# A change to a kernel

A Trainium2 kernel in raw Bass. Each change is traced through the code before it is run; then its result is given, and at the end why.

## The inputs

From the reference program:

~~~python
kernel_name = 'mk_prb_d1_jaxref_r8_3a9162'
~~~

The reference program's inputs, by name, type and shape:

~~~text
L0_attn_x: float32 [8, 512, 128]
L0_attn_norm_w: float32 [128]
L0_attn_in_proj_w: float32 [512, 128]
L0_attn_conv_w: float32 [256, 1, 4]
L0_attn_conv_b: float32 [256]
L0_attn_x_proj_w: float32 [40, 256]
L0_attn_dt_proj_w: float32 [256, 8]
L0_attn_dt_proj_b: float32 [256]
L0_attn_A_log: float32 [256, 16]
L0_attn_D_param: float32 [256]
L0_attn_out_proj_w: float32 [128, 256]
L0_ffn_w_router: float32 [8, 128]
L0_ffn_w_gate: float32 [8, 128, 352]
L0_ffn_w_up: float32 [8, 128, 352]
L0_ffn_w_down: float32 [8, 352, 128]
~~~

## The kernel

This version passes the check below. Parts that the changes do not touch are left out, as marked.

~~~python
import numpy as np
import concourse.bass as bass
from concourse import mybir
from contextlib import ExitStack
FP32 = mybir.dt.float32
FP16 = mybir.dt.float16
ALU = mybir.AluOpType
ACT = mybir.ActivationFunctionType
AX = mybir.AxisListType
def build(nc, x, norm_w, w_in, conv_w, conv_b, x_proj, dt_proj, dt_b, a_log, d_par, w_out,
          w_router, w_gu, w_dn, ident, rank8, before, tri, lanes, lanes16, xn_rows, y_slots, b_rows, out):
    P = 128
    NB, T, H = 8, 512, 128
    HW = H + 2
    TT = T // P
    NT = NB * TT
    NH = 2
    C = NH * P
    S = 16
    K = conv_w.shape[0]
    R = dt_proj.shape[0]
    E, F = w_gu.shape[0], w_gu.shape[2] // 2
    NF = 3
    FS = F // NF
    FW = F - (NF - 1) * FS
    FN = [FS] * (NF - 1) + [FW]
    NJ = 72
    assert NJ * P >= 2 * NT * P + E * (P - 1)
    CH = 4
    NXS = 5
    NW = 4
# ... lines 32 to 34 left out
    RMS_EPS = float(np.finfo(np.float32).eps)
# ... lines 36 to 40 left out
    with ctx:
# ... lines 42 to 46 left out
        rank_sb = sb("rank_sb", [P, E])
# ... lines 48 to 59 left out
        wr_sb = sb("wr_sb", [P, E])
# ... lines 61 to 70 left out
        lanes_sb = sb("lanes_sb", [1, NJ])
        lanes16_sb = sb("lanes16_sb", [P, (P + NJ) * NG8 + NT], FP16)
        before_sb = sb("before_sb", [P, P])
        tri_sb = sb("tri_sb", [P, 2, NT * E + E])
        one_sb = sb("one_sb", [P, 1])
        totc = sb("totc", [P, 2])
        stat = sb("stat", [P, NT, 6])
        which = sb("which", [P, NJ])
# ... lines 79 to 84 left out
        sel = sb("sel", [P, NT, E])
        tiles = sb("tiles", [P, E])
        ends = [sb(f"ends{i}", [P, 2 * E]) for i in range(2)]
        base = sb("base", [P, E])
# ... lines 89 to 94 left out
        hi_val = [sb(f"hi_val{i}", [P, NJ, NG8], FP16) for i in range(NSLOT)]
        src = sb("src", [P, NJ], mybir.dt.int32)
        slot = sb("slot", [P, 2, NT], mybir.dt.int32)
        tsum = sb("tsum", [1, NJ])
        texp = sb("texp", [1, NJ], mybir.dt.int32)
# ... lines 100 to 134 left out
        part_of = lambda i: wgu_sb[i // 2][:, (i % 2) * NT * E:(i % 2 + 1) * NT * E].rearrange("p (n e) -> p n e", e=E)
        lg, key, oh1, oh2 = [part_of(i) for i in range(4)]
        rank = wgu_sb[2][:, 0:NT * E].rearrange("p (n e) -> p n e", e=E)
        count = wgu_sb[2][:, NT * E:NT * E + E]
        tkey = wgu_sb[0][0:1, 0:NJ * E].rearrange("p (j e) -> p j e", e=E)
        red4 = wgu_sb[1][:, 512:512 + NT * 4].rearrange("p (n e) -> p n e", e=4)
        red2 = wgu_sb[1][:, 640:640 + NT * 2].rearrange("p (n e) -> p n e", e=2)
        tred4 = wgu_sb[1][0:1, 0:NJ * 4].rearrange("p (j e) -> p j e", e=4)
        tred2 = wgu_sb[1][0:1, 288:288 + NJ * 2].rearrange("p (j e) -> p j e", e=2)
        lane128 = lanes16_sb[:, 0:P * NG8].rearrange("p (l n) -> p l n", n=NG8)
        lane72 = lanes16_sb[:, P * NG8:(P + NJ) * NG8].rearrange("p (l n) -> p l n", n=NG8)
        val = lanes16_sb[:, (P + NJ) * NG8:(P + NJ) * NG8 + NT]
# ... lines 147 to 151 left out
        second, wts = st_flat[:, 0:NJ], st_flat[:, NJ:2 * NJ]
        assert NH * C == T and K == TT
        bank = [ctx.enter_context(nc.psum_tensor(f"bank{i}", [P, 512], FP32)) for i in range(8)]
        DBU = bank[0:2]
        XD = bank[5]
        HT = [bank[2 + q][:, :].rearrange("p (a c) -> p a c", a=2) for q in range(2)]
        YB = bank[2:4]
        FB = bank[4:6]
        GB, UB = bank[6], bank[7]
        DAB2, DAB3 = (bank[0], bank[1]), (bank[0], bank[1], bank[5])
        XHB, LGB, MAP = bank[6], bank[7], bank[6]
        z_bank = lambda b: FB[0] if b else UB
        names = """in_taps in_first in_late in_rest sp_relu sp_one c_own0 c_own1 c_own2 c_own3 in_x0 in_x1 in_x2 in_x3 w_in0 w_in1 w_in2 w_in3 w_scaled ones rk_mm xs_in0 xs_in1
                   xs_in2 xs_in3 xs_in4 wt_set which_rdy wt_rdy xn_o0 xn_o1 xt_mm xt_rdy th_rdy ga_rdy hid_rdy dn_mm ys_rdy ys_out0 ys_out1 first0
                   first1 first2 first3 first4 first5 first6 first7 both0 both1 both2 both3 both4 both5 both6 both7 part_mm comb dbuT_a sp_corr a_ready stats_bn st rms_rt xn_w xh_w
                   xh_pe xhT_c lgmm oh_out rt top_rdy sel_rdy tot_mm tot_out rk_out slot_rdy texp_rdy lohi_rdy lo_rdy hi_set hi_rdy map_mm src_rdy
                   exp_rt x_pad acc_w g_mm u_mm bct_rdy dbu_p row_mm dbu_0 b_st b_in0 b_in1 c_in0 c_in1
                   br_mm dbu_rdy da_rdy h_rdy p_rdy acc_mm y_out dd_rdy xc_mm x_th x_half u_rdy v_mm
# ... lines 170 to 176 left out
        assert len(SLOTS) == NJ
# ... lines 178 to 239 left out
        def _(sp):
# ... lines 241 to 244 left out
            for dst, src_of in ((dtw_sb, dt_proj), (wr_sb[:, :], w_router), (xp_sb[:, :, :], x_proj),
                                (a_sb[:, :, :], a_log), (rank_sb[:, :], rank8), (before_sb[:, :], before), (tri_sb[:, :, :], tri),
                                (lanes_sb[:, :], lanes), (lanes16_sb[:, :], lanes16), (d_sb[:, :], d_par), (wo_sb[:, :, :], w_out)):
                sp.dma_start(dst, src_of).then_inc(s["in_rest"], 16)
            def rows_kept(i):
                sp.wait_ge(s["xn_w"], (i + 1) * NT // 2)
# ... lines 251 to 257 left out
            def weights(j):
                wait(sp, "dn_mm", j - NW + 1)
                i = j % NW
                e = sp.value_load(texp[0:1, bass.ds(j, 1)], min_val=0, max_val=E - 1)
# ... lines 262 to 268 left out
            def rows_in(b, c):
# ... lines 270 to 273 left out
                sp.dma_start(b_ring[c % 2], b_rows[bass.ds(b * 2 * S + c * CH, CH), :].rearrange("(a s) t -> a (s t)", a=1).to_broadcast([P, CH * T])).then_inc(s[f"b_in{c % 2}"], 16)
            def spread_rows(dst, row, n):
                src_of = b_rows[bass.ds(row, n), :].rearrange("(a s) t -> a (s t)", a=1).to_broadcast([P, n * T])
# ... lines 277 to 285 left out
            def step(b, k):
# ... lines 287 to 302 left out
                if j is not None:
                    store(j)
                    if j + NW < NJ:
# ... lines 306 to 322 left out
            sp.wait_ge(s["texp_rdy"], 1)
# ... lines 324 to 344 left out
        def correct(eng, ops, b, hf):
            eng.wait_ge(s["sp_corr"], b)
            eng.wait_ge(s["sp_sum"], 2 * b + hf + 1)
            ops.tensor_tensor(sp_m[:, hf, :], sp_m[:, hf, :], sp_e[:, hf, :], ALU.subtract).then_inc(s["sp_rem"], 1)
# ... lines 349 to 353 left out
        def softplus(eng, ops, b, q, halves=(0, 1)):
            eng.wait_ge(s["sp_ln"], b + 2)
            wait(eng, "da_rdy", 2 * S * (b - 1))
            if b == 1:
                eng.wait_ge(s["p_rdy"], 8)
            for hf in halves:
                eng.wait_ge(s["sp_rem"], 2 * b + hf + 1)
                ops.tensor_tensor(delta[q][:, hf, :], sp_d[:, hf, :], sp_m[:, hf, :], ALU.add).then_inc(s["delta_rdy"], 1)
        def input_scale(eng, ops, b, q, halves=(0, 1)):
            if b == 2:
                eng.wait_ge(s["dut_mm"], 2)
            for hf in halves:
                eng.wait_ge(s["delta_rdy"], 2 * b + hf + 1)
                ops.tensor_tensor(du[q][:, hf, :], delta[q][:, hf, :], u_sb[b % 3][:, hf, :], ALU.mult).then_inc(s["du_rdy"], 1)
        @block.scalar
        def _(act):
            for dst, src_of in ((win_sb[:, :], w_in), (nw_sb[:, :], norm_w), (id_sb[:, :], ident)):
                act.dma_start(dst, src_of).then_inc(s["in_first"], 16)
            for dst, src_of in ((cb_sb[:, :], conv_b), (dtb_sb[:, :], dt_b)):
                act.dma_start(dst, src_of).then_inc(s["in_late"], 16)
            def root(n, sl):
                act.wait_ge(s["st"], n)
                nc.scalar.activation(both[1][:, :, sl], both[0][:, :, sl], ACT.Sqrt).then_inc(s["rms_rt"], 1)
            def xh_out(b):
                act.wait_ge(s["xh_pe"], b + 1)
# ... lines 379 to 385 stand in the diff
            def spread_choices():
                act.wait_ge(s["top_rdy"], 1)
                nc.scalar.activation(p2[:, :], kk[:, :], ACT.Exp).then_inc(s["exp_rt"], 1)
            root(ST_ROOT, slice(0, TT))
            xh_out(0)
            def decay(n):
                b, k = n // S, n % S
                i = IN_SBUF.index(n)
                for hf in range(NH):
                    if i >= ND:
                        act.wait_ge(s["h_rdy"], 2 * IN_SBUF[i - ND] + hf + 1)
                    if k == 0:
                        act.wait_ge(s["delta_rdy"], 2 * b + hf + 1)
                    nc.scalar.activation(da_of(n)[:, hf, :], delta[b % 2][:, hf, :], ACT.Exp,
                                         scale=a_sb[:, hf, k:k + 1]).then_inc(s["da_rdy"], 1)
            def decay_bank(n, hf):
                b, k = n // S, n % S
                m = 2 * k + hf
                wait(act, "p_rdy", freed(b, m))
# ... lines 405 to 410 left out
            def scaled(n):
# ... lines 412 to 416 left out
                    act.wait_ge(s["dbu_rdy"], 2 * turned_before(n - 1))
                else:
                    act.wait_ge(s["h_rdy"], 2 * (n - 1))
                    if b:
                        act.wait_ge(s["dut_rdy"], 2 * (b - 4))
                for t in range(TT):
                    last = nc.scalar.activation(dbuT[k % 2][:, t, :], duT[:, t, :], ACT.Copy,
                                                scale=bc_sb[q][:, t, k:k + 1])
                last.then_inc(s["dbuT_a"], 1)
            def input_turned(i):
                if i == 1:
                    act.wait_ge(s["o_rdy"], 5)
                for c in range(2):
                    act.wait_ge(s["dut_mm"], 2 * i + c + 1)
                    at = bank[2 + c] if i == 0 else FB[1 - c]
                    nc.scalar.activation(duT[:, 2 * c:2 * c + 2, :], at[:, :].rearrange("p (a c) -> p a c", a=2),
                                         ACT.Copy).then_inc(s["dut_rdy"], 1)
            def step0(k):
                if k + 2 < S:
# ... lines 436 to 441 stand in the diff
                    decay_bank(S, 0)
                if k == 3:
                    half_tanh(1, 1)
                if b_turn(k) is not None:
                    xh_out(b_turn(k))
                if k == 6:
                    rows(1)
                if k in (7, 8):
                    magnitudes(1, k - 7)
                    vanishing(1, k - 7)
                if k == 8:
                    totals_out()
# ... lines 454 to 465 stand in the diff
                more = b < NB - 1
                if b < 6:
                    decay_bank(g, 1)
                elif b == 6:
                    if k == 0:
                        decay_bank(g, 1)
                        y_evac(b - 1)
                        input_turned(1)
                    if k + 1 < S and g + 1 not in BY_PE:
                        decay_bank(g + 1, 0)
                elif k == 0:
                    decay(g + 1)
                if k == 0 and b != 6:
                    y_evac(b - 1)
                if b == NB - 1 and k == TURNED + 2:
                    y_evac(b)
                if b == 7:
                    if k + 2 < S:
                        decay(g + 2)
# ... lines 485 to 517 left out
            def early(b, k):
# ... lines 519 to 526 left out
                if k in (TANH0, 14) and b + 2 < NB:
                    half_tanh(b + 2, k // 14)
# ... lines 529 to 537 left out
            def z_gate(b, k):
# ... lines 539 to 542 left out
                if 0 < b < 6:
# ... lines 544 to 548 left out
                    nc.scalar.activation(du_t[:, hf, :], z_bank(b)[:, :], ACT.Copy)
# ... lines 550 to 553 left out
            def projected(b):
                act.wait_ge(s["o_mm"], b + 1)
                act.wait_ge(s["z_rdy"], 2 * b + 3)
                nc.scalar.activation(du_t[:, 1, :], FB[0][:, :], ACT.Copy).then_inc(s["o_ev"], 1)
            def y_evac(b):
                last = (b + 1) * S if b < NB - 1 else (NB - 1) * S + TURNED + 1
                for i in range(2):
                    wait(act, "acc_mm", 2 * last - 1 + i)
                    at = y_sb if b < NB - 1 else y_end
                    nc.scalar.activation(at[:, 2 * i:2 * i + 2, :], HT[i], ACT.Copy).then_inc(s["y_out"], 1)
            def slots_out(j):
                act.wait_ge(s["xt_mm"], j + 1)
                wait(act, "u_mm", j - 1)
                nc.scalar.activation(xT[j % 2][:, :], XD[:, 0:P], ACT.Copy).then_inc(s["xt_rdy"], 1)
# ... lines 568 to 576 left out
            def out_out(j):
# ... lines 578 to 580 left out
                nc.scalar.activation(ys[j % 2][:, :], XD[:, P:P + H], ACT.Copy, scale=wts[:, j:j + 1]).then_inc(s["ys_rdy"], 1)
            def silu(c, hf):
# ... lines 583 to 585 left out
                nc.scalar.activation(u_sb[c % 3][:, hf, :], FB[hf][:, :], ACT.Silu,
                                     bias=cb_sb[:, hf:hf + 1]).then_inc(s["u_rdy"], 1)
            def half_tanh(c, hf):
                act.wait_ge(s["xc_mm"], 2 * c + hf + 1)
                wait(act, "du_rdy", 2 * (c - 2))
                if c == 2:
                    act.wait_ge(s["p_rdy"], 16)
                at = u_sb[c % 3][:, hf, :]
                nc.scalar.activation(at, FB[0][:, :], ACT.Tanh, scale=0.5,
                                     bias=cbh_sb[:, hf:hf + 1]).then_inc(s["x_th"], 1)
                act.wait_ge(s["x_th"], 2 * (c - 1) + hf + 1)
                nc.scalar.activation(at, at, ACT.Identity, scale=0.5, bias=sign_sb[:, 2:3]).then_inc(s["x_half"], 1)
            def rows(c):
                act.wait_ge(s["br_mm"], c + 1)
                wait(act, "b_st", 16 * c)
                nc.scalar.activation(bct, FB[0][0:2 * S + R, :], ACT.Copy).then_inc(s["bct_rdy"], 1)
# ... lines 602 to 621 left out
            def columns(c):
                act.wait_ge(s["bc_mm"], 1 + max(c - 5, 0))
                nc.scalar.activation(bc_sb[c % 2][:, :, :], FB[c in (0, 6)][:, :].rearrange("p (t c) -> p t c", t=TT)[:, :, 0:2 * S],
                                     ACT.Copy).then_inc(s["bc_rdy"], 1)
# ... lines 626 to 639 left out
            nc.scalar.activation(cbh_sb[:, :], cb_sb[:, :], ACT.Copy, scale=0.5)
            act.wait_ge(s["a_ready"], 1)
            nc.scalar.activation(a_sb[:, :, :], a_sb[:, :, :], ACT.Copy, scale=-1.0).then_inc(s["a_ready"], 1)
# ... lines 643 to 648 left out
            half_tanh(1, 0)
# ... lines 650 to 659 left out
        def _(pool):
            with nc.allow_non_contiguous_dma(reason="taps over all partitions"):
                pool.dma_start(cw_sb[:, :, :].rearrange("p k c -> p (k c)"),
                               conv_w.rearrange("(a k) c -> a (k c)", a=1).to_broadcast([P, K * C])).then_inc(s["in_taps"], 16)
            nc.gpsimd.memset(xhT[:, :, 0:K - 1], 0.0).then_inc(s["x_pad"], 1)
            nc.gpsimd.memset(bct_full[:, :], 0.0).then_inc(s["x_pad"], 1)
            nc.gpsimd.memset(one_sb[:, :], 1.0).then_inc(s["ones"], 1)
            for i, v in enumerate((1.0, -1.0, 0.5)):
                nc.gpsimd.memset(sign_sb[:, i:i + 1], v).then_inc(s["ones"], 1)
            for i in range(2):
                nc.gpsimd.memset(ends[i][:, 0:E], 0.0).then_inc(s["ones"], 1)
            pool.wait_ge(s["in_first"], FIRST)
            pool.wait_ge(s["in_taps"], 16)
            nc.gpsimd.tensor_scalar(wk_sb[:, 0, :], win_sb[:, 0:C], nw_sb[:, 0:1], 1.0, ALU.mult, ALU.mult).then_inc(s["w_scaled"], 1)
            pool.wait_ge(s["w_scaled"], 1)
            for k in range(K - 1, -1, -1):
                nc.gpsimd.tensor_tensor(wk_sb[:, k, :], wk_sb[:, 0, :], cw_sb[:, k, :], ALU.mult).then_inc(s["w_scaled"], 1)
            nc.gpsimd.tensor_scalar(wz_sb[:, :], win_sb[:, C:2 * C], nw_sb[:, 0:1], 1.0, ALU.mult, ALU.mult).then_inc(s["w_scaled"], 1)
            def normal(n0, n1):
                for n in range(n0, n1):
                    nc.gpsimd.tensor_scalar(xn_all[:, n, 0:H], x_sb[:, n, :], mean[:, n:n + 1], rstd[:, n:n + 1],
                                            ALU.subtract, ALU.mult).then_inc(s["xn_w"], 1)
            pool.wait_ge(s["st"], ST_NORM)
            normal(0, TT)
            pool.wait_ge(s["st"], 2 * ST_NORM)
            normal(TT, NT)
            pool.wait_ge(s["in_rest"], REST)
# ... lines 687 to 695 stand in the diff
            def rt(ins):
                cnt[0] += 1
                ins.then_inc(s["rt"], 1)
                pool.wait_ge(s["rt"], cnt[0])
            def tree(dst, v, t4, t2, op):
                rt(nc.gpsimd.tensor_tensor(t4, v[:, :, 0:4], v[:, :, 4:8], op))
                rt(nc.gpsimd.tensor_tensor(t2, t4[:, :, 0:2], t4[:, :, 2:4], op))
                rt(nc.gpsimd.tensor_tensor(dst, t2[:, :, 0], t2[:, :, 1], op))
            pool.wait_ge(s["oh_out"], 1)
            nc.gpsimd.tensor_tensor(sel[:, :, :], oh1, oh2, ALU.add).then_inc(s["sel_rdy"], 1)
            rt(nc.gpsimd.tensor_tensor(kk[:, :], m2[:, :], m1[:, :], ALU.subtract))
            nc.gpsimd.tensor_tensor(kk[:, :], kk[:, :], irms[:, :], ALU.mult).then_inc(s["top_rdy"], 1)
            for hf in range(NH):
                raise_sum(pool, nc.gpsimd, 1, hf)
            pool.wait_ge(s["rk_out"], 1)
            pool.wait_ge(s["ones"], 6)
            e0, e1 = [v[:, E:] for v in ends]
            rt(nc.gpsimd.tensor_scalar(tiles[:, :], count, 63.5, 1.0 / P, ALU.add, ALU.mult))
            rt(nc.gpsimd.tensor_scalar(tiles[:, :], tiles[:, :], MAGIC, 0.0, ALU.add, ALU.add))
            rt(nc.gpsimd.tensor_scalar(tiles[:, :], tiles[:, :], -MAGIC, 0.0, ALU.add, ALU.add))
            rt(nc.gpsimd.tensor_copy(e0, tiles[:, :]))
            rt(nc.gpsimd.tensor_tensor(e1, e0, ends[0][:, E - 1:2 * E - 1], ALU.add))
            rt(nc.gpsimd.tensor_tensor(e0, e1, ends[1][:, E - 2:2 * E - 2], ALU.add))
            rt(nc.gpsimd.tensor_tensor(e1, e0, ends[0][:, E - 4:2 * E - 4], ALU.add))
            rt(nc.gpsimd.tensor_tensor(base[:, :], e1, tiles[:, :], ALU.subtract))
            rt(nc.gpsimd.tensor_scalar(base[:, :], base[:, :], float(P), 0.0, ALU.mult, ALU.add))
            rt(nc.gpsimd.tensor_tensor(rank, rank, base[:, :].unsqueeze(1).to_broadcast([P, NT, E]), ALU.add))
            for c, oh in enumerate((oh1, oh2)):
                rt(nc.gpsimd.tensor_tensor(key, oh, rank, ALU.mult))
                tree(slotf[:, c * NT:(c + 1) * NT], key, red4, red2, ALU.add)
            nc.gpsimd.tensor_copy(slot[:, :, :].rearrange("p c n -> p (c n)"), slotf[:, :]).then_inc(s["slot_rdy"], 1)
            rt(nc.gpsimd.tensor_scalar(hi[:, :], slotf[:, :], -63.5, 1.0 / P, ALU.add, ALU.mult))
            rt(nc.gpsimd.tensor_scalar(hi[:, :], hi[:, :], MAGIC, 0.0, ALU.add, ALU.add))
            rt(nc.gpsimd.tensor_scalar(hi[:, :], hi[:, :], -MAGIC, 0.0, ALU.add, ALU.add))
# ... lines 730 to 744 stand in the diff
                nc.gpsimd.indirect_dma_start(xs[i][:, :], None, xn_rows,
                                             bass.IndirectOffsetOnAxis(ap=src[:, j:j + 1], axis=0)).then_inc(s[f"xs_in{i}"], 16)
            def scaled(n):
                b, k = n // S, n % S
                if k == 0:
                    pool.wait_ge(s["du_rdy"], 2 * b + 2)
                c = k // CH
                if k % CH == 0 or n - 1 not in BY_POOL:
# ... lines 753 to 758 stand in the diff
                                        b_ring[c % 2][:, k % CH, :].unsqueeze(1).to_broadcast([P, NH, T]),
                                        ALU.mult).then_inc(s["dbu_p"], 1)
            def step(b, k):
                g = b * S + k
                if g + 1 in BY_POOL:
                    scaled(g + 1)
                j = tile(g)
                if j is not None and j + NXS - 1 < NJ:
                    load(j + NXS - 1)
                if b < NB - 1:
                    front(b + 1, (b + 1) % 2, k)
                if 0 < b < 6:
                    if k in (6, 9):
                        gate_z(b, k == 9)
                    if k == S - 2:
                        residual(b - 1)
            def gate_z(b, i):
                hf = 1 - i
                pool.wait_ge(s["z_one"], 2 * b - 1 + i)
                nc.gpsimd.tensor_tensor(zs_sb[:, hf, :], zs_sb[:, hf, :], du_t[:, hf, :], ALU.mult).then_inc(s["z_rdy"], 1)
# ... lines 779 to 782 left out
            def front(b, q, k):
# ... lines 784 to 787 left out
                if k in DELTA_AT[b - 1]:
                    softplus(pool, nc.gpsimd, b, q, (DELTA_AT[b - 1].index(k),))
# ... lines 790 to 821 left out
            for b in range(1, NB):
                for k in range(S):
# ... lines 824 to 826 left out
                    if b == 5 and k == S - 2:
                        wait(pool, "ys_out0", 16 * NJ // 2)
                        wait(pool, "ys_out1", 16 * NJ // 2)
# ... lines 830 to 833 left out
        def _(dve):
# ... lines 835 to 843 left out
            def norms(n0, n1, roots):
# ... lines 845 to 850 left out
                st(nc.vector.tensor_tensor(a, me, mo, ALU.subtract))
                st(nc.vector.tensor_tensor(var, stat[:, sl, 2], stat[:, sl, 5], ALU.add))
                st(nc.vector.scalar_tensor_tensor(a, a, 0.25, a, ALU.mult, ALU.mult))
                st(nc.vector.scalar_tensor_tensor(var, var, 1.0 / H, a, ALU.mult, ALU.add))
                st(nc.vector.tensor_scalar(both[0][:, 0, sl], var, LN_EPS, None, ALU.add))
                st(nc.vector.tensor_scalar(both[0][:, 1, sl], var, 1.0 + RMS_EPS, LN_EPS * RMS_EPS, ALU.mult, ALU.add))
                assert cnt[0] == begun + ST_ROOT
                st(nc.vector.tensor_tensor(mean[:, sl], me, mo, ALU.add))
                st(nc.vector.tensor_scalar(mean[:, sl], mean[:, sl], 0.5, None, ALU.mult))
                dve.wait_ge(s["rms_rt"], roots)
                st(nc.vector.reciprocal(inv, root))
                st(nc.vector.tensor_tensor(b, inv, inv, ALU.mult))
                st(nc.vector.tensor_tensor(b, b, under, ALU.mult))
                st(nc.vector.tensor_scalar(b, b, -0.5, 1.5, ALU.mult, ALU.add))
                st(nc.vector.tensor_tensor(inv, inv, b, ALU.mult))
                assert cnt[0] == begun + ST_NORM
            def rows_normed(n0, n1):
                for n in range(n0, n1):
                    nc.vector.tensor_scalar(xh_all[:, n, :], x_sb[:, n, :], mean[:, n:n + 1], sxh[:, n:n + 1],
                                            ALU.subtract, ALU.mult).then_inc(s["xh_w"], 1)
            def choices():
                bcast = lambda v: v[:, :].unsqueeze(2).to_broadcast([P, NT, E])
                ranks = rank_sb[:, :].unsqueeze(1).to_broadcast([P, NT, E])
                dve.wait_ge(s["in_rest"], REST)
                dve.wait_ge(s["lgmm"], NT)
                st(nc.vector.tensor_copy(lg, LGB[:, 0:NT * E].rearrange("p (n e) -> p n e", e=E)))
                for m, oh in ((m1, oh1), (m2, oh2)):
                    st(nc.vector.tensor_reduce(m[:, :], lg, AX.X, ALU.max))
                    st(nc.vector.tensor_tensor(key, lg, bcast(m), ALU.is_equal))
                    st(nc.vector.tensor_tensor(key, key, ranks, ALU.mult))
                    st(nc.vector.tensor_reduce(kk[:, :], key, AX.X, ALU.max))
                    last = nc.vector.tensor_tensor(oh, bcast(kk), ranks, ALU.is_equal)
                    if m is m1:
                        st(last)
                        st(nc.vector.scalar_tensor_tensor(lg, oh, -3.0e38, lg, ALU.mult, ALU.add))
                last.then_inc(s["oh_out"], 1)
            def weights():
# ... lines 888 to 890 left out
                st(nc.vector.tensor_tensor(p2[:, :], p2[:, :], p1[:, :], ALU.mult))
                st(nc.vector.tensor_tensor(p2[:, :], p2[:, :], p1[:, :], ALU.subtract))
                for i, p in enumerate((p1, p2)):
                    nc.vector.tensor_scalar(xn_all[:, :, H + i], p[:, :], 0.5, None, ALU.mult).then_inc(s["wt_set"], 1)
            def one_hots(g):
                n0, v0, i = g * NG8, g % (NT // NG8) * NG8, g % NSLOT
                spread = lambda v, n: v.unsqueeze(1).to_broadcast([P, n, NG8])
# ... lines 898 to 902 left out
                nc.vector.tensor_tensor(hi_val[i][:, :, :], lane72, spread(hi16[:, n0:n0 + NG8], NJ), ALU.is_equal).then_inc(s["hi_set"], 1)
                dve.wait_ge(s["hi_set"], g + 1)
                nc.vector.tensor_tensor(hi_val[i][:, :, :], hi_val[i][:, :, :], spread(val[:, v0:v0 + NG8], NJ), ALU.mult).then_inc(s["hi_rdy"], 1)
            def sources():
                dve.wait_ge(s["map_mm"], 2 * NT)
                st(nc.vector.tensor_copy(second, MAP[:, NJ:2 * NJ]))
                st(nc.vector.tensor_tensor(which[:, :], MAP[:, 0:NJ], second, ALU.add))
                st(nc.vector.tensor_scalar(wts, which[:, :], 0.0, None, ALU.is_gt))
                nc.vector.scalar_tensor_tensor(src[:, 0:NJ], which[:, :], 2048.0, wts, ALU.add, ALU.subtract).then_inc(s["src_rdy"], 1)
# ... lines 912 to 920 left out
            def scan(b, k, hf):
# ... lines 922 to 937 left out
                nc.vector.tensor_tensor_scan(at, da_of(n)[:, hf, :] if n in IN_SBUF else at, inp, 0.0,
                                             ALU.mult, ALU.add).then_inc(s["h_rdy"], 1)
            def product(b, k, hf):
# ... lines 941 to 952 left out
                nc.vector.tensor_tensor(h_sb[k % 2][:, hf, :], bank_of(b, 2 * k + hf)[:, :], row, ALU.mult).then_inc(s["p_rdy"], 1)
            def gate(b):
# ... lines 955 to 957 left out
                for hf in range(NH):
                    nc.vector.tensor_tensor(g_sb[:, hf, :], zs_sb[:, hf, :], YB[hf][:, :], ALU.mult).then_inc(s["g_rdy"], 1)
            def unit(c, hf):
                dve.wait_ge(s["x_half"], 2 * (c - 1) + hf + 1)
                at = u_sb[c % 3][:, hf, :]
                nc.vector.scalar_tensor_tensor(at, FB[0][:, :], cb_sb[:, hf:hf + 1], at,
                                               ALU.add, ALU.mult).then_inc(s["u_rdy"], 1)
# ... lines 965 to 969 left out
            def first_product(j):
                dve.wait_ge(s["th_rdy"], j + 1)
                wait(dve, "hid_rdy", j)
                nc.vector.scalar_tensor_tensor(ga[:, :], th[:, :], 1.0, GB[0:FW, 0:NF * P], ALU.add, ALU.mult).then_inc(s["ga_rdy"], 1)
            def second_product(j):
# ... lines 975 to 977 left out
                nc.vector.tensor_tensor(hid[j % 2][:, :], ga[:, :], UB[0:FW, 0:NF * P], ALU.mult).then_inc(s["hid_rdy"], 1)
            def combine(b):
                dve.wait_ge(s["part_mm"], b + 2)
                dve.wait_ge(s["o_rdy"], b + 1)
                a_b = acc[:, b * TT:(b + 1) * TT, :]
                nc.vector.tensor_tensor(a_b, (GB, UB)[(b + 1) % 2][:, :].rearrange("p (t c) -> p t c", t=TT), a_b,
                                        ALU.add).then_inc(s["comb"], 1)
            def step0(k):
                scan(0, k, 0)
                scan(0, k, 1)
                product(0, k, 0)
                product(0, k, 1)
                if k == 0:
                    unit(1, 0)
                if k in LATE_ROWS:
                    rows_normed(*LATE_ROWS[k])
                if k == 5:
                    st(nc.vector.reciprocal(irms[:, :], sxh))
                    st(nc.vector.tensor_tensor(irms[:, :], irms[:, :], rstd, ALU.mult))
                if k == 4:
# ... lines 998 to 1011 stand in the diff
                if b >= 6:
                    scan(b, k, 1)
                if j is not None:
                    first_product(j)
                product(b, k, 0)
                if b < 6:
                    scan(b, k, 1)
                if j is not None:
                    second_product(j)
                product(b, k, 1)
                if k == 0:
                    gate(b - 1)
                if b == 1 and k == 0:
                    sources()
                if b > 5 and k == PROJECT_AT[b] + 1:
                    store(b - 1, GB)
                if b == 7 and k in z_step(b):
                    z_gate(b, k)
                elif b == 6 and k - 1 in z_step(b):
                    z_gate(b, k - 1)
                if k in (UNIT0, 14) and b + 2 < NB:
                    unit(b + 2, k // 14)
                if b * S + k in COMBINE_AT:
                    combine(COMBINE_AT[b * S + k])
            def z_gate(b, k):
# ... lines 1037 to 1039 left out
                nc.vector.scalar_tensor_tensor(zs_sb[:, hf, :], zs_sb[:, hf, :], 1.0, z_bank(b)[:, :], ALU.add,
                                               ALU.mult).then_inc(s["z_rdy"], 1)
# ... lines 1042 to 1047 left out
            def lost(hf):
                dve.wait_ge(s["sp_one"], hf + 1)
                nc.vector.scalar_tensor_tensor(sp_y[:, hf, :], sp_d[:, hf, :], -1.0, sp_y[:, hf, :],
                                               ALU.add, ALU.subtract).then_inc(s["sp_sum"], 1)
            def regained(hf):
                dve.wait_ge(s["sp_sum"], hf + 1)
                dve.wait_ge(s["sp_relu"], hf + 1)
                nc.vector.tensor_tensor(sp_m[:, hf, :], sp_m[:, hf, :], sp_y[:, hf, :], ALU.subtract).then_inc(s["sp_rem"], 1)
# ... lines 1056 to 1059 left out
            def first_input(hf):
                dve.wait_ge(s["du_rdy"], hf + 1)
                nc.vector.tensor_tensor(dbu[0][:, hf, :], du[0][:, hf, :], bank[0][:, :], ALU.mult).then_inc(s["dbu_0"], 1)
# ... lines 1063 to 1084 left out
            for hf in range(NH):
                wait(dve, "acc_mm", 2 * S * (b + 1) - 1 + hf)
                dve.wait_ge(s["z_rdy"], 2 * b + 2)
                nc.vector.tensor_tensor(g_sb[:, hf, :], zs_sb[:, hf, :], YB[hf][:, :], ALU.mult).then_inc(s["g_rdy"], 1)
# ... lines 1089 to 1093 left out
        @block.tensor
        def _(pe):
            MM = nc.tensor.matmul
            wk_flat = wk_sb[:, :, :].rearrange("p k c -> p (k c)")
            def keep(at, start=True):
                MM(at, id_sb[:, :], wk_flat[:, 0:at.shape[1]], start=start, stop=True, skip_group_check=True)
            def xh_turn(b):
                if b > 0:
                    pe.wait_ge(s["xhT_c"], b)
                for t in range(TT):
                    pe.wait_ge(s["xh_w"], b * TT + t + 1)
                    last = nc.tensor.transpose(XHB[:, t * P:(t + 1) * P], xh_all[:, b * TT + t, :], id_sb[:, :])
                last.then_inc(s["xh_pe"], 1)
            def logits(b):
                pe.wait_ge(s["xhT_c"], b + 1)
                for t in range(TT):
                    MM(LGB[:, (b * TT + t) * E:(b * TT + t + 1) * E], xhT[:, b, K - 1 + t * P:K - 1 + (t + 1) * P], wr_sb[:, :],
                       start=True, stop=True).then_inc(s["lgmm"], 1)
            def totals():
# ... lines 1113 to 1124 stand in the diff
                    last = MM(LGB[:, NT * E:NT * E + E], col(i), tri_sb[:, i, NT * E:], start=(i == 0), stop=(i == 1))
                last.then_inc(s["rk_mm"], 1)
            def inverse(g):
                pe.wait_ge(s["lo_rdy"], g + 1)
                pe.wait_ge(s["hi_rdy"], g + 1)
                at = g // (NT // NG8) * NJ
                for i in range(NG8):
                    MM(MAP[:, at:at + NJ], lo_oh[g % NSLOT][:, :, i], hi_val[g % NSLOT][:, :, i], start=(g == 0 and i == 0),
                       stop=(g == 7 and i == NG8 - 1)).then_inc(s["map_mm"], 1)
            sel_v = sel[:, :, :].rearrange("p n e -> p (n e)")
            def dbu_turn(b, k, halves=(0, 1)):
                n = b * S + k
                pe.wait_ge(s["dbuT_a"], turned_before(n) + 1)
                for hf in halves:
                    wait(pe, "p_rdy", freed(b, 2 * k + hf))
                    at = bank_of(b, 2 * k + hf)
                    for t in range(TT):
                        last = nc.tensor.transpose(at[:, t * P:(t + 1) * P], dbuT[k % 2][:, t, hf * P:(hf + 1) * P], id_sb[:, :])
                    last.then_inc(s["dbu_rdy"], 1)
            def input_turn(b, q):
# ... lines 1145 to 1147 left out
                if b == 6:
                    pe.wait_ge(s["u_rdy"], 2 * NB)
# ... lines 1150 to 1153 left out
                for i in range(2):
                    for t in (2 * i, 2 * i + 1):
                        for hf in range(NH):
                            at = FB[1 - i] if b else bank[2 + i]
                            last = nc.tensor.transpose(at[:, (t % 2) * C + hf * P:(t % 2) * C + (hf + 1) * P],
                                                       du[q][:, hf, t * P:(t + 1) * P], id_sb[:, :])
                    last.then_inc(s["dut_mm"], 1)
            def accumulate(n):
                b, k = n // S, n % S
                if b == NB - 1 and k > TURNED:
                    for hf in range(NH):
                        wait(pe, "p_rdy", 2 * n + hf + 1)
                        MM(YB[hf][:, :], id_sb[:, :], h_sb[k % 2][:, hf, :], start=False, stop=(k == S - 1),
# ... lines 1167 to 1171 left out
                for i in range(2):
                    for t in (2 * i, 2 * i + 1):
                        for hf in range(NH):
                            last = MM(HT[i][:, t % 2, hf * P:(hf + 1) * P], h_sb[k % 2][:, hf, t * P:(t + 1) * P], id_sb[:, :],
                                      is_transpose=True, start=(k == 0 and t % 2 == 0 and hf == 0), stop=(k == S - 1),
                                      skip_group_check=True)
                    last.then_inc(s["acc_mm"], 1)
            def skip(b, banks=(0, 1)):
                if b == 0:
                    pe.wait_ge(s["dd_rdy"], NH)
                for i in banks:
                    for t in (2 * i, 2 * i + 1):
                        for hf in range(NH):
                            last = MM(HT[i][:, t % 2, hf * P:(hf + 1) * P], u_sb[b % 3][:, hf, t * P:(t + 1) * P], dd_sb[:, hf, :],
                                      start=False, stop=False, skip_group_check=True)
            def conv(c, hf, taps):
                at = FB[hf if c == 0 else 0]
                if 0 in taps:
                    if c in (1, 2) and hf:
                        pe.wait_ge(s["u_rdy"], 2 * c + 1)
# ... lines 1192 to 1201 left out
                for tap in taps:
                    if c == 0 and hf == 0:
                        pe.wait_ge(s["w_scaled"], 1 + K - tap)
                    last = MM(at[:, :], wk_sb[:, tap, hf * P:(hf + 1) * P], xhT[:, c, tap:tap + T],
                              start=(tap == taps[0] if c == 0 else tap == 0), stop=(tap == taps[-1] if c == 0 else tap == K - 1))
                    if tap == (0 if c == 0 else K - 1):
                        last.then_inc(s["xc_mm"], 1)
            def rows(c):
                pe.wait_ge(s["u_rdy"], 2 * c + 2)
# ... lines 1211 to 1216 left out
                for hf in range(NH):
                    last = MM(FB[0][0:2 * S + R, :], xp_sb[:, hf, :], u_sb[c % 3][:, hf, :], start=(hf == 0), stop=(hf == 1))
                last.then_inc(s["br_mm"], 1)
            def steps_mm(c, hf):
# ... lines 1221 to 1223 left out
                MM(FB[0 if c else hf][:, :], dtw_sb[:, hf * P:(hf + 1) * P], bct_full[2 * S:2 * S + R, :],
                   start=True, stop=True).then_inc(s["v_mm"], 1)
            def columns(c):
# ... lines 1227 to 1230 left out
                elif c == 6:
                    pe.wait_ge(s["ys_rdy"], NJ)
                elif c:
                    pe.wait_ge(s["z_rdy"], 2 * c)
                for t in range(TT):
                    last = nc.tensor.transpose(FB[c in (0, 6)][:, t * P:(t + 1) * P], bct_full[:, t * P:(t + 1) * P], id_sb[:, :])
                last.then_inc(s["bc_mm"], 1)
            def z_mm(b, k):
# ... lines 1239 to 1250 left out
                MM(z_bank(b)[:, :], wz_sb[:, hf * P:(hf + 1) * P], xhT[:, b, K - 1:], start=True,
                   stop=True).then_inc(s["z_mm"], 1)
            def y_turn(b):
                pe.wait_ge(s["y_out"], 2 * b + 2)
                at = y_sb if b < NB - 1 else y_end
                for hf in range(NH):
                    for t in range(TT):
                        last = MM(YB[hf][:, t * P:(t + 1) * P], at[:, t, hf * P:(hf + 1) * P], id_sb[:, :], is_transpose=True,
                                  start=(t == 0), stop=(b < NB - 1), skip_group_check=True)
                    last.then_inc(s["yb_mm"], 1)
            def part(b, c):
                if c == 0:
                    if b in (5, 1):
                        pe.wait_ge(s["ga_rdy"], NJ)
                        wait(pe, "o_rdy", 6 if b == 1 else 0)
                    elif b in (0, 2):
                        pe.wait_ge(s["hid_rdy"], NJ)
# ... lines 1268 to 1272 left out
                last = MM((GB, UB)[i % 2][:, :], id_sb[:, :], yg[i % 4][:, c, :], start=(c == 0), stop=(c == 1 and b < 5),
                          skip_group_check=True)
                if c:
                    last.then_inc(s["part_mm"], 1)
            def last_parts(c):
# ... lines 1278 to 1282 left out
                for h in range(2):
                    MM((GB, UB)[h][:, 0:2 * H], id_sb[:, :], yg[i % 4][:, c, 2 * h * H:2 * (h + 1) * H], start=(c == 0), stop=False,
                       skip_group_check=True)
            def project(b, at, half=None):
                pe.wait_ge(s["g_rdy"], 2 * b + 2)
                for t in range(TT) if half is None else (2 * half, 2 * half + 1):
                    for hf in range(NH):
                        last = MM(at[:, t * H:(t + 1) * H], g_sb[:, hf, t * P:(t + 1) * P], wo_sb[:, hf, :],
                                  start=(hf == 0 and half is None), stop=(hf == 1), skip_group_check=True)
                if half != 0:
                    last.then_inc(s["o_mm"], 1)
# ... lines 1294 to 1300 left out
            def down(j):
                wait(pe, "hid_rdy", j + 1)
                wait(pe, "ys_rdy", j)
                wait(pe, "xt_rdy", min(j + 3, NJ))
                for c in range(NF):
                    last = MM(XD[:, P:P + H], hid[j % 2][0:FN[c], c * P:(c + 1) * P], wd_sb[j % NW][0:FN[c], c, :], start=(c == 0), stop=(c == NF - 1))
                last.then_inc(s["dn_mm"], 1)
            def gate(j):
                pe.wait_ge(s["xt_rdy"], j + 1)
                pe.wait_ge(s[f"w_in{j % NW}"], 32 * (j // NW + 1))
                wait(pe, "ga_rdy", j)
                for c in range(NF):
                    last = MM(GB[0:FW, c * P:(c + 1) * P], wgu_sb[j % NW][:, c * FS:c * FS + FW], xT[j % 2][:, :], start=True, stop=True)
                last.then_inc(s["g_mm"], 1)
            def up(j):
                wait(pe, "hid_rdy", j)
                for c in range(NF):
                    last = MM(UB[0:FW, c * P:(c + 1) * P], wgu_sb[j % NW][:, F + c * FS:F + c * FS + FW], xT[j % 2][:, :], start=True, stop=True)
                last.then_inc(s["u_mm"], 1)
            def step0(k):
                if k == 1:
                    dbu_turn(0, 2, (0,))
                    accumulate(0)
                    dbu_turn(0, 2, (1,))
# ... lines 1325 to 1330 stand in the diff
                        dbu_turn(0, k + 1, (0, 1) if k == 0 else (0,))
                for g in MAP_STEP.get(k, ()):
                    inverse(g)
                if k in (2, 3):
                    conv(1, 1, (2 * k - 4, 2 * k - 3))
                if k == 5:
                    rows(1)
                if k in SKIPPED0:
# ... lines 1339 to 1346 stand in the diff
                    conv(2, 1, (2 * k - 26, 2 * k - 25))
                if k + 1 in z_step(0):
                    z_mm(0, k)
                if b_turn(k) is not None:
                    xh_turn(b_turn(k))
                for i in LOGITS_AT.get(k, ()):
                    logits(i)
                if k == 7:
                    steps_mm(1, 0)
                    steps_mm(1, 1)
                if k in (0, 4):
                    keep(LGB[:, 2 * C - 2 * H + 2 * E:])
                if k >= 12:
                    keep(MAP[:, 2 * NJ:], k == 12)
                    keep(MAP[:, 2 * NJ:], False)
            def step(b, k):
                g = b * S + k
                prev, here, nxt, nn = tile(g - 1), tile(g), tile(g + 1), tile(g + 2)
                if k == 0:
# ... lines 1366 to 1408 left out
                if b == 5 and k >= 12 or b == 6 and k < 7:
                    pe.wait_ge(s["ga_rdy"], NJ)
                    keep(GB[:, 0:256 if g + 1 in BY_PE else 512])
                elif b == 7 and k in (1, 3, 5, 12):
                    pe.wait_ge(s["hid_rdy"], NJ)
# ... lines 1414 to 1418 left out
                elif k == PROJECT_AT[b]:
                    pe.wait_ge(s["w_scaled"], 7)
                    pe.wait_ge(s["u_rdy"], 2 * (b + 2) + 1)
# ... lines 1422 to 1429 left out
            for i in range(3):
                MM(LGB[:, :], id_sb[:, :], win_sb[:, :], start=True, stop=True)
# ... lines 1432 to 1440 left out
            MM(bank[0][:, :], id_sb[0:2 * S, 0:1].to_broadcast([2 * S, P]), bct_full[0:2 * S, :],
# ... lines 1442 to 1450 left out
            keep(LGB[:, 2 * C - 2 * H + 2 * E:])
# ... lines 1452 to 1457 left out
            for hf in range(NH):
                pe.wait_ge(s["g_rdy"], 2 * (NB - 1) + hf + 1)
                for i in range(2):
                    for t in (2 * i, 2 * i + 1):
                        last = MM((GB, UB)[i][:, (t % 2) * H:(t % 2 + 1) * H], g_sb[:, hf, t * P:(t + 1) * P], wo_sb[:, hf, :],
                                  start=False, stop=(hf == NH - 1), skip_group_check=True)
                    if hf == NH - 1:
                        last.then_inc(s["o_mm"], 1)
# ... lines 1466 to 1520 left out
~~~

## The check

Each version is built for the chip and then run in the instruction-level simulator with its race detector on. The run must end, and the outputs must be finite and agree with the reference within bounds. A version can fail by a data race, a semaphore race, a deadlock, NaN or inf, wrong values, a read of memory that it has not written, or a refusal by the build. The simulator fills memory that was never written with NaN and refuses most reads of bytes that still belong to an earlier tile.

## Change 1, to the kernel above

~~~diff
--- before.py
+++ after.py
@@ -379,7 +379,7 @@
                 nc.scalar.activation(xhT[:, b, K - 1:], XHB[:, :], ACT.Copy).then_inc(s["xhT_c"], 1)
             def totals_out():
                 act.wait_ge(s["tot_mm"], 1)
-                nc.scalar.activation(totc[:, :], LGB[:, 0:2], ACT.Copy).then_inc(s["tot_out"], 1)
+                nc.scalar.activation(totc[:, :], LGB[:, NT * E + E:NT * E + E + 2], ACT.Copy).then_inc(s["tot_out"], 1)
             def ranks_out():
                 act.wait_ge(s["rk_mm"], 1)
                 nc.scalar.activation(wgu_sb[2][:, 0:NT * E + E], LGB[:, 0:NT * E + E], ACT.Copy).then_inc(s["rk_out"], 1)
@@ -436,6 +436,10 @@
                     scaled(k + 2)
                 if k in z_step(0):
                     z_gate(0, k)
+                if k == 9:
+                    ranks_out()
+                if k == 15:
+                    half_tanh(2, 1)
                 if k + 2 < S:
                     decay(k + 2)
                 elif k + 1 == S:
@@ -454,12 +458,11 @@
                 if k == 9:
                     spread_choices()
                     rounded(1)
-                    ranks_out()
                 if k == 10:
                     corrected(1)
                     logarithm(1)
-                if k in (12, 15):
-                    half_tanh(2, k // 15)
+                if k == 12:
+                    half_tanh(2, 0)
             def step(b, k):
                 g = b * S + k
                 prev, here, nxt, nn = tile(g - 1), tile(g), tile(g + 1), tile(g + 2)
@@ -687,9 +690,9 @@
             nc.gpsimd.tensor_scalar(wo_sb[:, :, :], wo_sb[:, :, :], 0.5, 1.0, ALU.mult, ALU.mult).then_inc(s["w_scaled"], 1)
             for hf in range(NH):
                 nc.gpsimd.tensor_scalar(dd_sb[:, hf, :], id_sb[:, :], d_sb[:, hf:hf + 1], 1.0, ALU.mult, ALU.mult).then_inc(s["dd_rdy"], 1)
+            pool.wait_ge(s["xh_w"], NT)
+            pool.wait_ge(s["xn_w"], NT)
             for b in range(NB):
-                pool.wait_ge(s["xh_w"], b * TT + TT)
-                pool.wait_ge(s["xn_w"], b * TT + TT)
                 nc.gpsimd.tensor_tensor(acc[:, b * TT:(b + 1) * TT, :], x_sb[:, b * TT:(b + 1) * TT, :],
                                         xn_all[:, b * TT:(b + 1) * TT, 0:H], ALU.add).then_inc(s["acc_w"], 1)
             cnt = [0]
@@ -730,15 +733,17 @@
             rt(nc.gpsimd.tensor_scalar(lo[:, :], hi[:, :], -float(P), 0.0, ALU.mult, ALU.add))
             nc.gpsimd.tensor_tensor(lo16[:, :], lo[:, :], slotf[:, :], ALU.add).then_inc(s["lohi_rdy"], 1)
             nc.gpsimd.tensor_copy(hi16[:, :], hi[:, :]).then_inc(s["lohi_rdy"], 1)
+            rt(nc.gpsimd.tensor_tensor(tkey[:, :, :], lanes_sb[0:1, 0:NJ].unsqueeze(2).to_broadcast([1, NJ, E]),
+                                       ends[1][0:1, E:2 * E].unsqueeze(1).to_broadcast([1, NJ, E]), ALU.is_ge))
+            tree(tsum[:, :], tkey, tred4, tred2, ALU.add)
+            nc.gpsimd.tensor_scalar(texp[:, 0:NJ], tsum[:, :], float(E - 1), None, ALU.min).then_inc(s["texp_rdy"], 1)
+            pool.wait_ge(s["u_rdy"], 5)
             for hf in range(NH):
                 correct(pool, nc.gpsimd, 1, hf)
-            softplus(pool, nc.gpsimd, 1, 1)
+            softplus(pool, nc.gpsimd, 1, 1, (0,))
+            pool.wait_ge(s["hi_rdy"], 4)
+            softplus(pool, nc.gpsimd, 1, 1, (1,))
             input_scale(pool, nc.gpsimd, 1, 1)
-            for e in range(E):
-                rt(nc.gpsimd.tensor_scalar(tkey[:, :, e], lanes_sb[0:1, 0:NJ], ends[1][0:1, E + e:E + e + 1], 1.0,
-                                           ALU.is_ge, ALU.mult))
-            tree(tsum[:, :], tkey, tred4, tred2, ALU.add)
-            nc.gpsimd.tensor_scalar(texp[:, 0:NJ], tsum[:, :], float(E - 1), None, ALU.min).then_inc(s["texp_rdy"], 1)
             def load(j):
                 i = j % NXS
                 wait(pool, "wt_rdy", j - NXS + 1)
@@ -753,6 +758,7 @@
                     pool.wait_ge(s[f"b_in{c % 2}"], 16 * ((b - 1) * 2 + c // 2 + 1))
                 if n == S:
                     pool.wait_ge(s["dbu_rdy"], 2 * (S - 2))
+                    pool.wait_ge(s["hi_rdy"], 6)
                 else:
                     pool.wait_ge(s["h_rdy"], 2 * (n - 1))
                 nc.gpsimd.tensor_tensor(dbu[k % 2][:, :, :], du[b % 2][:, :, :],
@@ -998,14 +1004,16 @@
                     unit(1, 1)
                 if k == 7:
                     choices()
-                if k in (12, 15):
-                    unit(2, k // 15)
+                if k == 15:
+                    unit(2, 1)
                 if k in z_step(0):
                     z_gate(0, k)
                 if k == 10:
                     weights()
                 for g in HOT_STEP.get(k, ()):
                     one_hots(g)
+                if k == 12:
+                    unit(2, 0)
             def step(b, k):
                 j = tile(b * S + k)
                 scan(b, k, 0)
@@ -1113,12 +1121,12 @@
                 pe.wait_ge(s["sel_rdy"], 1)
                 pe.wait_ge(s["ones"], 1)
                 for i in range(2):
-                    last = MM(LGB[:, i:i + 1], sel_v[:, i * P:(i + 1) * P], one_sb[:, :], start=True, stop=True)
+                    last = MM(LGB[:, NT * E + E + i:NT * E + E + i + 1], sel_v[:, i * P:(i + 1) * P], one_sb[:, :], start=True, stop=True)
                 last.then_inc(s["tot_mm"], 1)
+                MM(LGB[:, 0:NT * E], before_sb[:, :], sel_v, start=True, stop=False)
             def ranking():
                 pe.wait_ge(s["tot_out"], 1)
                 col = lambda i: totc[:, i:i + 1].to_broadcast([P, P])
-                MM(LGB[:, 0:NT * E], before_sb[:, :], sel_v, start=True, stop=False)
                 for i in range(2):
                     MM(LGB[:, 0:NT * E], col(i), tri_sb[:, i, 0:NT * E], start=False, stop=(i == 1))
                 for i in range(2):
@@ -1325,6 +1333,8 @@
                 else:
                     if k > 2:
                         dbu_turn(0, k, (1,))
+                    if k == 9:
+                        ranking()
                     if k > 0:
                         accumulate(k - 1)
                     if k + 1 < S:
@@ -1339,8 +1349,6 @@
                     skip(0, (SKIPPED0.index(k),))
                 if k == 8:
                     totals()
-                if k == 9:
-                    ranking()
                 if k in (10, 11):
                     conv(2, 0, (2 * k - 20, 2 * k - 19))
                 if k in (13, 14):
~~~

### Trace

1. The hunks, in order, with no judgement.
   - `totals_out` reads `LGB[:, NT * E + E:NT * E + E + 2]` instead of `LGB[:, 0:2]`.
   - ACT `step0`: `ranks_out()` at k=9 and `half_tanh(2, 1)` at k=15 move ahead of the decays. `half_tanh(2, 0)` stays at k=12.
   - Pool: the `xh_w`/`xn_w` waits become two waits for NT before the `acc` adds.
   - Pool: the `tkey`/`tsum`/`texp` work moves ahead of `correct`. Eight `tensor_scalar` become one broadcast `tensor_tensor`. New waits are `u_rdy` 5 and `hi_rdy` 4, and `softplus` is split by half.
   - Pool `scaled(S)` gains a wait for `hi_rdy` 6.
   - DVE: `unit(2, 0)` moves after `one_hots` at k=12.
   - PE: `totals` writes the new columns, and the `before_sb` matmul moves from `ranking` into `totals`.
   - PE: `ranking()` moves early in step 9, before `accumulate(8)`.

2. Columns of LGB. NT=32. `NJ * P >= 2 * NT * P + E * (P - 1)` reads 9216 >= 8192 + 127E, and `tree` folds 8 values by halves, so E=8. Ranks occupy columns 0 to 255, counts 256 to 263, totals 264 and 265. `keep(LGB[:, 2 * C - 2 * H + 2 * E:])` starts at 512-256+16=272. The column ranges are disjoint and inside the 512-column bank.

3. Do the `start=True` flags harm the split accumulation? Totals column 264 starts, then 265 starts, then the rank columns start. By the Trainium skill's PSUM page, a first matmul clears written bits over the bank but leaves the data, so the totals stay readable. The `before_sb` partial sum has its bits set last. The two later `start=False` matmuls on columns 0:256 add, provided nothing starts in bank 7 in between. The printed `keep` on LGB runs once before `step0` and in it at k 0 and 4 only, outside steps 8 to 9. `z_bank(0)` is UB, also bank 7, but `z_step(0)` is left out, so it is not guessed at. The count group starts only after the rank group stops. On the printed lines the sums are right.

4. Ordering of the moved matmul against ACT. PE now issues:
   - two totals matmuls, with `last.then_inc(s["tot_mm"], 1)` on the second;
   - `MM(LGB[:, 0:NT * E], before_sb[:, :], sel_v, start=True, stop=False)`, with no wait in front.

   ACT does `act.wait_ge(s["tot_mm"], 1)` and then reads `LGB[:, 264:266]`. `tot_mm` releases ACT when the second totals matmul completes, while the 256-column fp32 matmul is next on PE. Does anything hold that matmul until ACT has read? The only wait for it is `pe.wait_ge(s["tot_out"], 1)`, now the first line of `ranking` in step 9, after the matmul. Does anything hold ACT until the matmul ends? The matmul increments nothing, and ACT's wait is met by the instruction before it. So the two are unordered both ways.

5. Do disjoint columns excuse this? LGB is `bank[7]`, one 2 KiB bank, and both accesses cover all 128 partitions, hence the same quadrants. The Trainium skill's PSUM page says that a TensorE write and a ScalarE read in one bank and quadrant collide even at disjoint columns, and that ordering must be by bank and quadrant rather than by address. The earlier code put this matmul behind `tot_out`, which ordered the whole bank. The kernel keeps that discipline elsewhere: `down` writes `XD[:, P:P + H]` only after `wait(pe, "xt_rdy", min(j + 3, NJ))`, the count of ACT copies out of `XD[:, 0:P]`. The new pair has no such edge. If ACT is already parked at its wait, its read falls in the matmul's stream; if it is late, the pair is still unordered.

6. `ranking` ahead of `accumulate(8)`: can PE and ACT lock? PE step 9 first finishes `dbu_turn(0, 9, (1,))`, then waits `tot_out`. ACT reaches `totals_out` at the end of its step 8, after `decay(10)`, whose printed waits concern earlier scans. The inputs of those scans were turned before PE's step 9. ACT's early `ranks_out` in step 9 needs `rk_mm`, which PE gives before `accumulate(8)`. No cycle on the printed lines.

7. `sel_rdy` for `totals`: pool reaches `sel` after all `acc` adds. The old last trip of that loop already required `xh_w` 32 and `xn_w` 32, so the combined wait asks for no larger final value. It closes there.

8. Pool's `texp` block. `tkey` covers `wgu_sb[0][0:1, 0:576]`, over `lg` and `key`. `tred4` and `tred2` cover `wgu_sb[1]` 0:288 and 288:432, over `oh1` and `oh2`. The last printed readers of those are the pool's own `key` multiplies and trees, each closed by `rt`, and PE reads `sel`, a separate buffer. The comparison has [1, 72, 8] on all operands, all in SBUF, with `ends[1]` finished by earlier `rt` steps. `texp_rdy` now lets SP load weights earlier, but it follows the final tree and the last reads of `rank` in `wgu_sb[2]`. It closes.

9. `u_rdy` 5: `silu` of block 0 gives 2, `unit(1, 0)` and `unit(1, 1)` make 4, `unit(2, 0)` at DVE k=12 makes 5. `unit(2, 0)` follows `one_hots`, which would need `lohi_rdy`; pool raises that before waiting. PE's `conv(2, 1)` at k=13 waits `u_rdy` 5, met by DVE step 12. ACT's `half_tanh(2, 1)` at k=15 follows PE's taps at k 13 and 14, and its `p_rdy` 16 covers products through k=7. No cycle is printed.

10. `hi_rdy` 4 and 6 are reached by groups 3 and 5 of `one_hots`, but `HOT_STEP` is left out. ACT's `decay_bank(S, 0)` at k=15 sits behind unseen lines. Nothing printed shows those groups depending on the pool work that waits for them.

11. Weighing. The values and the semaphore counts hold on the printed lines. The one definite fault is the ACT read of bank 7 and the PE write of bank 7, which lost their order when the `before_sb` matmul moved ahead of the `tot_out` wait. It is reached once, in step 8 of the first block, on every schedule. The remaining doubt is whether the detector counts disjoint columns in one bank; the check names a PSUM bank conflict among its data races. The forecast is a data race as the first failure.

Verdict before the run: it fails with a data race (chance of passing: 18 in 100).

### Result

The version was refused by the build.

~~~text
AssertionError: tensor_tensor on nc.gpsimd: is_ge with in0 dt.float32, in1 dt.float32 and out dt.float32 has no Pool-engine datapath: with a floating-point out the Pool engine runs only pow, or add, subtract and mult on floating-point inputs (neuron-cc: NCC_IBIR766 "the Pool engine only supports pow/add/subtract/mult for float TensorTensor", or NCC_IXCG966 / NCC_IXCG083 when in0 is a 32- or 64-bit integer); use nc.vector.tensor_tensor
  line 1526, in kernel: build(nc, *args, xn_rows, y_slots, b_rows, out)
  line 662, in build: @block.gpsimd
  line 736, in _: rt(nc.gpsimd.tensor_tensor(tkey[:, :, :], lanes_sb[0:1, 0:NJ].unsqueeze(2).to_broadcast([1, NJ, E]),
~~~

## Trying a fix

The build message names line 736: `nc.gpsimd.tensor_tensor` into `tkey` with `ALU.is_ge`, in0, in1 and out all float32. The Pool engine has no path for that; it runs only pow, add, subtract and mult there. Change 1 set it off by folding eight `tensor_scalar` comparisons, which the build took, into one broadcast `tensor_tensor`. A repair must keep the single broadcast and compare in a permitted form: subtract first, then `tensor_scalar` with `is_ge` 0.0, with `rt` between. Both operands are small whole numbers, so the sign is exact. No other printed Pool `tensor_tensor` compares. Steps 4 and 5 also hold: the `before_sb` matmul writes `bank[7]` unordered with the `totc` read. That line returns behind `tot_out`; `ranking()` stays early.

~~~diff
--- before.py
+++ after.py
@@ -735,5 +735,6 @@
             nc.gpsimd.tensor_copy(hi16[:, :], hi[:, :]).then_inc(s["lohi_rdy"], 1)
             rt(nc.gpsimd.tensor_tensor(tkey[:, :, :], lanes_sb[0:1, 0:NJ].unsqueeze(2).to_broadcast([1, NJ, E]),
-                                       ends[1][0:1, E:2 * E].unsqueeze(1).to_broadcast([1, NJ, E]), ALU.is_ge))
+                                       ends[1][0:1, E:2 * E].unsqueeze(1).to_broadcast([1, NJ, E]), ALU.subtract))
+            rt(nc.gpsimd.tensor_scalar(tkey[:, :, :], tkey[:, :, :], 0.0, 1.0, ALU.is_ge, ALU.mult))
             tree(tsum[:, :], tkey, tred4, tred2, ALU.add)
             nc.gpsimd.tensor_scalar(texp[:, 0:NJ], tsum[:, :], float(E - 1), None, ALU.min).then_inc(s["texp_rdy"], 1)
@@ -1124,8 +1125,8 @@
                     last = MM(LGB[:, NT * E + E + i:NT * E + E + i + 1], sel_v[:, i * P:(i + 1) * P], one_sb[:, :], start=True, stop=True)
                 last.then_inc(s["tot_mm"], 1)
-                MM(LGB[:, 0:NT * E], before_sb[:, :], sel_v, start=True, stop=False)
             def ranking():
                 pe.wait_ge(s["tot_out"], 1)
                 col = lambda i: totc[:, i:i + 1].to_broadcast([P, P])
+                MM(LGB[:, 0:NT * E], before_sb[:, :], sel_v, start=True, stop=False)
                 for i in range(2):
                     MM(LGB[:, 0:NT * E], col(i), tri_sb[:, i, 0:NT * E], start=False, stop=(i == 1))
~~~

The subtraction and the scalar comparison are both forms that the Pool engine already runs in this kernel, and `rt` counts the extra instruction by itself. The rank matmul again follows ACT's read of bank 7. No space is added. The remaining risk is a fault that the build refusal hid: the new waits for `hi_rdy` and `u_rdy`, the earlier `half_tanh(2, 1)` and the earlier `texp_rdy` all touch left-out lines. A pass is more likely than not. Chance of passing: 77 in 100.

The patched version passed the check.

The run confirms that the build takes the subtraction and the scalar comparison, and that the values pass; it was not run on a chip. The patch cures the fault and keeps the broadcast. It gives up the early `before_sb` matmul, a hunk no run tested alone. A `tot_out` wait before that matmul in `totals` is another place, which no run tested. "A repair must keep the single broadcast" says too much: the eight `tensor_scalar` comparisons, which the build took in the first kernel, are also a legal form; the broadcast is kept by choice. "Both operands are small whole numbers" rests, for `lanes`, on contents not printed, though likely.

## Why change 1 failed

The instruction form decides. By the build's message, a comparison that Pool accepts against a per-partition scalar may have no path against a second float tensor. Before the change, `ends[1][0:1, E + e:E + e + 1]` entered as such a scalar, one `e` at a time, which kept these lines legal. For finite values the sign of the difference gives the same 0 or 1.

On a chip. The build refuses this version, so no program exists and nothing reaches a chip.

The trace in hindsight. Step 8 went wrong. It quoted the comparison's shape, "[1, 72, 8] on all operands, all in SBUF", and ended "It closes" without asking whether Pool has `is_ge` for two float tensors. The printed Pool code gave a hint: its `tensor_tensor` lines before the change use only add, subtract and mult, `is_ge` stood only in `tensor_scalar`, and the `is_equal` comparisons of two tensors stand on `nc.vector`. That is suggestive rather than proof; the rule itself is in the message.

Steps 4, 5 and 11 named a bank conflict between `totals_out` and the moved `before_sb` matmul. The build stopped first, and the patched version puts that matmul back behind `pe.wait_ge(s["tot_out"], 1)`, so no run tested the pair. By the Trainium skill's PSUM page it is a genuine hazard, but step 11 ranked it first without allowing for an earlier refusal. Step 11 also said that "the check names a PSUM bank conflict among its data races"; the check as printed names a data race but no PSUM bank conflict.

To carry over. When scalar-operand comparisons on the Pool engine are merged into one broadcast `tensor_tensor`, check that the operation and dtypes are allowed in that form; per the message, float output permits only pow, or add, subtract and mult on floating-point inputs.
